# A change to a kernel

A Trainium2 kernel in raw Bass. Each change is traced through the code before it is run; then its result is given, and at the end why.

## The inputs

From the reference program:

~~~python
kernel_name = 'mk_adj_preln_d1_adj_r2_df2ebb'
_drawn_inputs = setup_inputs
def setup_inputs(seed: int=0):
    np.random.seed(seed)
    _w = jnp.asarray
    def _rec_inputs():
        import jax
        import jax.numpy as jnp
        _gk = jax.random.key(seed)
        x = -0.0001538 + 1 * jax.random.normal(jax.random.fold_in(_gk, 1), (32, 256, 384), jnp.float32)
        _a = jax.random.bernoulli(jax.random.fold_in(_gk, 2), 0.0625, (32, 256, 256))
        _a = jnp.logical_or(_a, jnp.eye(256, dtype=bool))
        adj = _a
        return (x, adj)
    x, adj = _rec_inputs()
    def _L0_gnn_setup():
        import jax, jax.numpy as jnp
        import numpy as np
        B, S, H = (4, 1024, 384)
        NUM_HEADS = 6
        HEAD_SIZE = H // NUM_HEADS
        NEG = -9000000000000000.0
        def _heads(x):
            b, s, _ = x.shape
            return x.reshape(b, s, NUM_HEADS, HEAD_SIZE).transpose(0, 2, 1, 3)
        key = jax.random.key(seed)
        ks = jax.random.split(key, 10)
        seq_inputs = jax.random.normal(ks[0], (B, S, H), dtype=jnp.float32)
        gm = jax.random.randint(ks[1], (B, S, S), 0, 2) > 0
        graph_mask = gm | jnp.eye(S, dtype=bool)[None]
        sc = 1.0 / np.sqrt(H)
        Wq = jax.random.normal(ks[2], (H, H), dtype=jnp.float32) * sc
        bq = jnp.zeros((H,), dtype=jnp.float32)
        Wk = jax.random.normal(ks[3], (H, H), dtype=jnp.float32) * sc
        bk = jnp.zeros((H,), dtype=jnp.float32)
        Wv = jax.random.normal(ks[4], (H, H), dtype=jnp.float32) * sc
        bv = jnp.zeros((H,), dtype=jnp.float32)
        Wf = jax.random.normal(ks[5], (H, H), dtype=jnp.float32) * sc
        bf = jnp.zeros((H,), dtype=jnp.float32)
        return {'seq_inputs': seq_inputs, 'Wq': Wq, 'bq': bq, 'Wk': Wk, 'bk': bk, 'Wv': Wv, 'bv': bv, 'Wf': Wf, 'bf': bf, 'graph_mask': graph_mask}
    _L0_gnn_all = _L0_gnn_setup()
    _L0_gnn_in = {k: v for k, v in _L0_gnn_all.items() if k in ('Wq', 'bq', 'Wk', 'bk', 'Wv', 'bv', 'Wf', 'bf')}
    del _L0_gnn_all
    return {'x': x, 'adj': adj, 'L0_gnn_Wq': _L0_gnn_in['Wq'], 'L0_gnn_bq': _L0_gnn_in['bq'], 'L0_gnn_Wk': _L0_gnn_in['Wk'], 'L0_gnn_bk': _L0_gnn_in['bk'], 'L0_gnn_Wv': _L0_gnn_in['Wv'], 'L0_gnn_bv': _L0_gnn_in['bv'], 'L0_gnn_Wf': _L0_gnn_in['Wf'], 'L0_gnn_bf': _L0_gnn_in['bf']}
def setup_inputs(seed=0):
    import zlib
    import numpy as np
    out = dict(_drawn_inputs(seed))
    spreads = {'L0_gnn_bq': (0.0, 0.8),
     'L0_gnn_bk': (0.0, 0.8),
     'L0_gnn_bv': (0.0, 0.1),
     'L0_gnn_bf': (0.0, 0.1)}
    factors = {}
    for name, (base, spread) in spreads.items():
        noise = np.random.default_rng([zlib.crc32(name.encode()), seed]).standard_normal(out[name].shape)
        drawn = base * np.exp(spread * noise) if base else spread * noise
        out[name] = jnp.asarray(drawn.astype(out[name].dtype))
    for name, factor in factors.items():
        out[name] = (out[name] * factor).astype(out[name].dtype)
    return out
~~~

## The kernel

This version passes the check below. Parts that the changes do not touch are left out, as marked.

~~~python
import math
from contextlib import ExitStack
import concourse.bass as bass
from concourse import mybir
F32 = mybir.dt.float32
F16 = mybir.dt.float16
I32 = mybir.dt.int32
ALU = mybir.AluOpType
ACT = mybir.ActivationFunctionType
AX_X = mybir.AxisListType.X
P = 128
HEADS = 6
# ... lines 13 to 21 left out
EXPONENT = 0x7F800000
WARM_UPS = 22
WARM_UPS_MORE = 14
FAR = 3.0e38
RING = 4
def gnn_attention(nc, x, adj, Wq, bq, Wk, bk, Wv, bv, Wf, bf, out):
    B, S, H = x.shape
    D = H // HEADS
    C = H // P
# ... lines 31 to 37 stand in the diff
    with ctx:
        def sb(name, shape, dt):
            return ctx.enter_context(nc.sbuf_tensor(name, shape, dt))
        def bank(name):
            return ctx.enter_context(nc.psum_tensor(name, [P, 512], F32))
        def sem(name):
            return ctx.enter_context(nc.semaphore(name))
        w_raw = sb("w_raw", [P, 4, C, H], F32)
        w_hi = sb("w_hi", [P, 4, C, H], F16)
        w_lo = sb("w_lo", [P, 4, C, H], F16)
# ... lines 48 to 51 left out
        bf_row = sb("bf_row", [1, H], F32)
        ones_row = sb("ones_row", [1, P], F32)
        bf_full = sb("bf_full", [P, H], F32)
# ... lines 55 to 72 left out
        x_in = [sb(f"x_in{p}", [P, QT, H], F32) for p in range(RING)]
        adj_in = [sb(f"adj_in{p}", [P, QT, S], adj.dtype) for p in range(2)]
        residual = [sb(f"residual{p}", [P, QT, H], F32) for p in range(RING)]
        mask = [sb(f"mask{p}", [P, QT, S], F32) for p in range(2)]
# ... lines 77 to 81 left out
        normed = sb("normed", [P, QT, H], F32)
        h_rows = sb("h_rows", [P, 2, C, QT, P], F16)
        h_cols = [sb(f"h_cols{p}", [P, 2, C, S], F16) for p in range(2)]
        qk32 = [sb(f"qk32_{j}", [P, 2, S], F32) for j in range(C)]
        split = [[sb(f"split{p}_{j}", [P, 4, S], F16) for j in range(C)] for p in range(2)]
        v_hi = [sb(f"v_hi{p}", [P, QT, HEADS, V1], F16) for p in range(2)]
        v_lo = [sb(f"v_lo{p}", [P, QT, HEADS, D], F16) for p in range(2)]
        logits = [sb(f"logits{u}", [P, 2, S], F32) for u in range(3)]
        least = [sb(f"least{u}", [P, 2], F32) for u in range(3)]
        raised = [sb(f"raised{u}", [P, 2], F32) for u in range(3)]
        probs = [sb(f"probs{u}", [P, 2, S], F32) for u in range(3)]
        p_rows = [sb(f"p_rows{u}", [P, 2, 2, S], F16) for u in range(UNITS)]
        p_cols = [sb(f"p_cols{u}", [P, 2, 2, QT, P], F16) for u in range(UNITS)]
        inv_sum = [sb(f"inv_sum{t}", [P, HEADS], F32) for t in range(QT)]
        context = [sb(f"context{t}", [P, HEADS, D], F32) for t in range(QT)]
# ... lines 97 to 110 stand in the diff
        adj_loaded = [sem(f"adj_loaded{p}") for p in range(2)]
        p_placed = [sem(f"p_placed{u}") for u in range(UNITS)]
        out_stored = [sem(f"out_stored{t}") for t in range(QT)]
        dve_chain = sem("dve_chain")
        pool_const = sem("pool_const")
        peak_ready = sem("peak_ready")
        peaks_spread = sem("peaks_spread")
        peaks_joined = sem("peaks_joined")
        pool_chain = sem("pool_chain")
# ... lines 120 to 136 left out
        h_hi_ready = sem("h_hi_ready")
        h_lo_ready = sem("h_lo_ready")
        h_placed = sem("h_placed")
        qk_ready = sem("qk_ready")
        qk32_ready = sem("qk32_ready")
        qk_hi_ready = sem("qk_hi_ready")
        qk_lo_ready = sem("qk_lo_ready")
        v_ready = sem("v_ready")
        v_hi_ready = sem("v_hi_ready")
        v_lo_ready = sem("v_lo_ready")
        scores_ready = sem("scores_ready")
        logits_ready = sem("logits_ready")
        probs_ready = sem("probs_ready")
        raised_ready = sem("raised_ready")
        p_hi_ready = sem("p_hi_ready")
        p_lo_ready = sem("p_lo_ready")
        pt_ready = sem("pt_ready")
        pt_hi_ready = sem("pt_hi_ready")
        pt_lo_ready = sem("pt_lo_ready")
        ctx_ready = sem("ctx_ready")
        inv_ready = sem("inv_ready")
        context_ready = sem("context_ready")
        ct_ready = sem("ct_ready")
        ct_hi_ready = sem("ct_hi_ready")
        ct_lo_ready = sem("ct_lo_ready")
        out_ready = sem("out_ready")
        result_ready = sem("result_ready")
        class Batch:
            def __init__(self, k):
                self.k, self.parity, self.slot = k, k % 2, k % RING
            def __add__(self, n):
                return Batch(self.k + n)
            def exists(self):
                return 0 <= self.k < B
            def count(self, per, extra=0):
                return self.k * per + extra
            def dma_count(self, buffers):
                return (self.k // buffers + 1) * 16
        def wait(eng, s, value):
# ... lines 176 to 190 stand in the diff
        def cycles(cycle):
            for k in range(1, B - 1):
                cycle(Batch(k))
        x_v = x.rearrange("b (t p) h -> b p t h", p=P)
        adj_v = adj.rearrange("b (t p) k -> b p t k", p=P)
        out_v = out.rearrange("b (t p) h -> b t p h", p=P)
        block = ctx.enter_context(nc.Block())
        @block.sync
        def _(sp):
# ... lines 200 to 203 left out
            def store(b, t):
                wait(sp, result_ready, b.count(2, t + 1))
                sp.dma_start(out_v[b.k, t], result[t][:]).then_inc(out_stored[t], 16)
            def transpose_probs(b, u):
                wait(sp, p_lo_ready, b.count(UNITS, u + 1))
# ... lines 209 to 231 left out
            def cycle(b):
                here, before, front = b.exists(), (b + -1).exists(), (b + 1).exists()
                if before:
                    transpose_probs(b + -1, 4)
                if (b + -2).exists():
                    store(b + -2, 0)
                if before:
                    transpose_probs(b + -1, 5)
                if here:
                    transpose_probs(b, 0)
                if (b + -2).exists():
                    store(b + -2, 1)
                if here and (b + 4).exists():
                    wait(sp, residual_ready, b.count(2, 2))
                    load_x(b + 4)
                if here:
                    transpose_probs(b, 1)
                if (b + 2).exists():
                    transpose_h(b + 2)
                if here:
                    transpose_probs(b, 2)
                if (b + 3).exists() and front:
                    wait(sp, mask_ready, (b + 1).count(2, 2))
                    load_adj(b + 3)
                if here:
# ... lines 257 to 267 left out
            def store_last(t):
                sp.wait_ge(result_ready, LAST.count(2, t + 1))
                sp.dma_start(out_v[LAST.k, t], normed[:, t]).then_inc(out_stored[t], 16)
            transpose_probs(PREV, 4)
            store(PREV + -1, 0)
            transpose_probs(PREV, 5)
            transpose_probs(LAST, 0)
            store(PREV + -1, 1)
            for u in (1, 2, 3):
                transpose_probs(LAST, u)
            store(PREV, 0)
            store(PREV, 1)
            store_last(0)
            store_last(1)
            for t in range(QT):
                sp.wait_ge(out_stored[t], 16 * (B + 1))
        @block.gpsimd
        def _(pool):
# ... lines 286 to 293 left out
            def make_mask(b):
                wait(pool, adj_loaded[b.parity], b.dma_count(2))
                wait(pool, logits_ready, (b + -1).count(2 * UNITS, 0))
# ... lines 297 to 303 left out
            def add_bias(b):
                wait(pool, x_loaded[b.slot], b.dma_count(RING))
                if (b + -RING).exists():
                    wait(pool, result_ready, (b + -RING).count(2, 2))
                for t in range(QT):
                    pool.tensor_tensor(residual[b.slot][:, t], x_in[b.slot][:, t], bf_full[:],
                                       ALU.add).then_inc(residual_ready, 1)
            def probs_lo(b, u):
                wait(pool, p_hi_ready, b.count(UNITS, u + 1))
                pool.tensor_tensor(p_rows[u][:, 1], probs[u % 3][:], p_rows[u][:, 0],
                                   ALU.subtract).then_inc(p_lo_ready, 1)
# ... lines 315 to 349 left out
            add_bias(Batch(0))
            probs_lo(Batch(0), 0)
            make_mask(Batch(1))
            probs_lo(Batch(0), 1)
            normalise(Batch(2))
            split_lo(Batch(1), 0)
            probs_lo(Batch(0), 2)
            split_lo(Batch(1), 1)
            probs_lo(Batch(0), 3)
            add_bias(Batch(1))
            probs_lo(Batch(0), 4)
            split_lo(Batch(1), 2)
            def cycle(b):
                here, before, front = b.exists(), (b + -1).exists(), (b + 1).exists()
                if before:
                    probs_lo(b + -1, 5)
                if (b + 2).exists():
                    normalise(b + 2)
                if here:
                    probs_lo(b, 0)
                if front:
# ... lines 371 to 386 stand in the diff
                    split_lo(b + 1, 2)
            cycles(cycle)
            def raise_last(u):
                pool.wait_ge(logits_ready, LAST.count(2 * UNITS, 2 * u + 2))
                pool.tensor_scalar(raised[u % 3][:], least[u % 3][:], P_RAISE, None, ALU.add).then_inc(raised_ready, 1)
            probs_lo(PREV, 5)
            raise_last(0)
            raise_last(1)
            probs_lo(LAST, 0)
            raise_last(2)
            probs_lo(LAST, 1)
            raise_last(3)
            probs_lo(LAST, 2)
            raise_last(4)
            probs_lo(LAST, 3)
            raise_last(5)
        @block.scalar
        def _(act):
            def exps(b, u):
                wait(act, p_lo_ready, b.count(UNITS, u - 2))
                wait(act, logits_ready, b.count(2 * UNITS, 2 * u + 2))
                act.activation(raised[u % 3][:], least[u % 3][:], ACT.Identity,
                               bias=p_raise[:, 0:1]).then_inc(raised_ready, 1)
                wait(act, raised_ready, b.count(UNITS, u + 1))
                for a in range(2):
                    act.activation(probs[u % 3][:, a], logits[u % 3][:, a], ACT.Exp,
                                   bias=raised[u % 3][:, a:a + 1], scale=-1.0).then_inc(probs_ready, 1)
            def probs_hi(b, u):
                wait(act, probs_ready, b.count(2 * UNITS, 2 * u + 2))
                act.activation(p_rows[u][:, 0], probs[u % 3][:], ACT.Copy).then_inc(p_hi_ready, 1)
            def h_hi_part(b):
                for n, (c0, c1, src) in enumerate(((0, 2, R_HT[0]), (2, 3, R_HT[1]))):
                    wait(act, ht_ready, b.count(2, n + 1))
                    act.activation(h_cols[b.parity][:, 0, c0:c1].rearrange("p c s -> p (c s)"),
                                   src[:, 0:(c1 - c0) * S], ACT.Relu).then_inc(h_hi_ready, 1)
# ... lines 422 to 427 left out
            def qk_full(b, j):
                wait(act, qk_ready, b.count(C, j + 1))
                for n in range(2):
                    act.activation(qk32[j][:, n], R_QK[j][:, n * S:(n + 1) * S], ACT.Identity,
                                   bias=qk_bias_s[:, n, j:j + 1], scale=qkv_ratio[:, n:n + 1])\
                       .then_inc(qk32_ready, 1)
            def v_hi_part(b, t):
                wait(act, v_ready, b.count(2, t + 1))
                act.activation(v_hi[b.parity][:, t, :, 0:D], R_V[t][:, 0:H].rearrange("p (h d) -> p h d", d=D),
# ... lines 437 to 443 stand in the diff
                               scale=w_scale(n)).then_inc(w_hi_ready, 1)
            def load_column(dst, src):
                act.dma_start(dst, src.rearrange("(c p) -> p c", p=P),
                              allow_slow_non_contiguous=True).then_inc(small_in, 16)
            load_column(qk_bias[:, 0], bq)
            load_column(qk_bias[:, 1], bk)
            load_column(bv_col[:], bv)
            act.dma_start(bf_row[:], bf.rearrange("(a n) -> a n", a=1)).then_inc(small_in, 16)
# ... lines 452 to 471 left out
            act.activation(bf_full[:], ctx_bank[:, 0:H], ACT.Copy).then_inc(bf_ready, 1)
            h_hi_part(Batch(1))
            exps(Batch(0), 0)
            probs_hi(Batch(0), 0)
            v_hi_part(Batch(0), 0)
            exps(Batch(0), 1)
            v_hi_part(Batch(0), 1)
            probs_hi(Batch(0), 1)
            qk_full(Batch(1), 0)
            exps(Batch(0), 2)
            probs_hi(Batch(0), 2)
            qk_full(Batch(1), 1)
            exps(Batch(0), 3)
            probs_hi(Batch(0), 3)
            qk_full(Batch(1), 2)
            h_hi_rows(Batch(2))
            exps(Batch(0), 4)
            probs_hi(Batch(0), 4)
            exps(Batch(0), 5)
            probs_hi(Batch(0), 5)
            v_hi_part(Batch(1), 0)
            act.wait_ge(scales_ready, 3)
            weights_hi(3)
            def cycle(b):
                here, before, front = b.exists(), (b + -1).exists(), (b + 1).exists()
                if here:
                    exps(b, 0)
                    probs_hi(b, 0)
                if here:
# ... lines 501 to 515 stand in the diff
                    exps(b, 3)
                    probs_hi(b, 3)
                if front:
                    qk_full(b + 1, 2)
                if here:
                    exps(b, 4)
                    probs_hi(b, 4)
                if before:
                    context_hi(b + -1, 1)
                if here:
                    exps(b, 5)
                    probs_hi(b, 5)
                if front:
                    v_hi_part(b + 1, 0)
            cycles(cycle)
            def exps_last(u):
                act.wait_ge(raised_ready, LAST.count(UNITS, u + 1))
                act.wait_ge(p_lo_ready, LAST.count(UNITS, u - 2))
                for a in range(2):
                    act.activation(probs[u % 3][:, a], logits[u % 3][:, a], ACT.Exp,
                                   bias=raised[u % 3][:, a:a + 1], scale=-1.0).then_inc(probs_ready, 1)
            def turned_hi(u, nth):
                act.wait_ge(pt_ready, nth)
                act.activation(p_cols[u][:, 0].rearrange("p a s q -> p (a s q)"), last_pt[u][:],
                               ACT.Copy).then_inc(pt_hi_ready, 1)
# ... lines 541 to 547 stand in the diff
            exps_last(1)
            probs_hi(LAST, 1)
            exps_last(2)
            probs_hi(LAST, 2)
            context_hi(PREV, 0)
            exps_last(3)
            probs_hi(LAST, 3)
            exps_last(4)
            exps_last(5)
            turned_hi(4, 1)
            context_hi(PREV, 1)
            turned_hi(5, 2)
            context_hi(LAST, 0)
            context_hi_last(UP_TO, 2)
            context_hi_last(FROM, 3)
        @block.vector
        def _(dve):
            chain = [0]
            def step(*instructions):
                for i in instructions:
                    i.then_inc(dve_chain, 1)
                chain[0] += len(instructions)
# ... lines 570 to 582 stand in the diff
                for n, (c0, c1, src) in enumerate(((0, 2, R_HT[0]), (2, 3, R_HT[1]))):
                    wait(dve, h_hi_ready, b.count(2, n + 1))
                    dve.scalar_tensor_tensor(
                        out=h_cols[b.parity][:, 1, c0:c1].rearrange("p c s -> p (c s)"), in0=src[:, 0:(c1 - c0) * S],
                        scalar=0.0, in1=h_cols[b.parity][:, 0, c0:c1].rearrange("p c s -> p (c s)"),
                        op0=ALU.max, op1=ALU.subtract).then_inc(h_lo_ready, 1)
            def h_lo_rows(b):
                for t in range(QT):
                    wait(dve, h_hi_ready, b.count(2, t + 1))
# ... lines 592 to 594 left out
            def qk_hi_part(b, j):
                wait(dve, qk32_ready, b.count(2 * C, 2 * j + 2))
                dve.tensor_copy(split[b.parity][j][:, 1:3], qk32[j][:]).then_inc(qk_hi_ready, 1)
            def v_lo_part(b, t):
                wait(dve, v_hi_ready, b.count(2, t + 1))
                dve.scalar_tensor_tensor(
                    out=v_lo[b.parity][:, t], in0=R_V[t][:, 0:H].rearrange("p (h d) -> p h d", d=D),
                    scalar=qkv_ratio[:, 2:3], in1=v_hi[b.parity][:, t, :, 0:D],
                    op0=ALU.mult, op1=ALU.subtract).then_inc(v_lo_ready, 1)
            def divide(b, t):
                wait(dve, ctx_ready, b.count(UNITS, C * (t + 1)))
                ctx_ps = ctx_of(b, t)
                dve.reciprocal(inv_sum[t][:], ctx_ps[:, :, D]).then_inc(inv_ready, 1)
                dve.wait_ge(inv_ready, b.count(2, t + 1))
                dve.tensor_tensor(context[t][:], ctx_ps[:, :, 0:D],
                                  inv_sum[t][:].unsqueeze(2).to_broadcast([P, HEADS, D]),
# ... lines 611 to 617 stand in the diff
                wait(dve, out_ready, b.count(2, t + 1))
                wait(dve, residual_ready, b.count(2, t + 1))
                wait(dve, out_stored[t], b.count(16, 16))
                dve.scalar_tensor_tensor(out=result[t][:], in0=out_of(b, t)[:, 0:H], scalar=out_unscale[:, 0:1],
                                         in1=residual[b.slot][:, t], op0=ALU.mult,
                                         op1=ALU.add).then_inc(result_ready, 1)
            def layer_stats(b, parts):
                if 0 in parts:
                    wait(dve, x_loaded[b.slot], b.dma_count(RING))
                for t in parts:
                    dve.bn_stats(out=stats[:, t], in_=x_in[b.slot][:, t]).then_inc(moments, 1)
# ... lines 629 to 647 left out
            def join_peaks(spread, cols, nth):
                dve.wait_ge(peaks_spread, nth)
                n = cols.stop - cols.start
                dve.tensor_reduce(peak_all[:, cols], spread[:, 0:n * P].rearrange("p (n q) -> p n q", n=n), AX_X,
                                  ALU.max).then_inc(peaks_joined, 1)
                dve.wait_ge(peaks_joined, nth)
            def weights_lo(n, nth, cols=slice(0, H)):
# ... lines 655 to 663 left out
            layer_stats(Batch(0), (0, 1))
# ... lines 665 to 676 left out
            join_peaks(peak_bank, slice(0, 4), 1)
            step(dve.tensor_scalar(qkv_bound[:, 0:2], peak_all[:, 0:2], LEAST, None, ALU.max),
                 dve.scalar_tensor_tensor(out=qkv_bound[:, 2:4], in0=peak_all[:, 0:2], scalar=float(H),
                                          in1=peak_all[:, 2:4], op0=ALU.mult, op1=ALU.add))
            step(dve.tensor_scalar(qkv_bound[:, 2:4], qkv_bound[:, 2:4], LEAST_QK, None, ALU.max))
            powers(slice(0, 4), qkv_bound, qkv_scale, qkv_unscale, 1)
# ... lines 683 to 686 left out
            layer_stats(Batch(1), (0,))
            qk_hi_part(Batch(0), 0)
            dve.wait_ge(w_in[2], 16)
            weight_peak(2, peak[:, 4:5]).then_inc(peak_ready, 1)
            qk_hi_part(Batch(0), 1)
            layer_stats(Batch(1), (1,))
            join_peaks(peak_bank, slice(4, 5), 2)
            step(dve.tensor_scalar(qkv_bound[:, 4:5], peak_all[:, 4:5], LEAST, None, ALU.max),
                 dve.tensor_scalar(qkv_bound[:, 5:6], peak_all[:, 4:5], float(H), LEAST, ALU.mult, ALU.max))
            powers(slice(4, 6), qkv_bound, qkv_scale, qkv_unscale, 2)
            layer_moments(Batch(1))
            step(dve.scalar_tensor_tensor(out=qkv_ratio[:, 2:3], in0=qkv_scale[:, 5:6], scalar=1.0 / H_SCALE,
                                          in1=qkv_unscale[:, 4:5], op0=ALU.mult, op1=ALU.mult))
# ... lines 700 to 706 stand in the diff
            mask_and_max(Batch(0), 0)
            mask_and_max(Batch(0), 1)
            h_lo_part(Batch(1))
            dve.wait_ge(w_in[3], 16)
            weight_peak(3, peak[:, 5:6]).then_inc(peak_ready, 1)
            v_lo_part(Batch(0), 0)
            mask_and_max(Batch(0), 2)
            v_lo_part(Batch(0), 1)
            layer_stats(Batch(2), (0, 1))
            layer_moments(Batch(2))
            mask_and_max(Batch(0), 3)
            qk_hi_part(Batch(1), 0)
            scale_output()
            mask_and_max(Batch(0), 4)
            qk_hi_part(Batch(1), 1)
            layer_stats(Batch(3), (0,))
            qk_hi_part(Batch(1), 2)
            mask_and_max(Batch(0), 5)
            h_lo_rows(Batch(2))
            layer_stats(Batch(3), (1,))
            layer_moments(Batch(3))
            def cycle(b):
                here, before, front = b.exists(), (b + -1).exists(), (b + 1).exists()
                if here:
                    mask_and_max(b, 0)
                if before:
                    divide(b + -1, 0)
                if here:
                    mask_and_max(b, 1)
# ... lines 736 to 751 stand in the diff
                    mask_and_max(b, 3)
                if before:
# ... lines 754 to 768 stand in the diff
                    finish(b + -1, 0)
                    context_lo(b + -1, 1)
            cycles(cycle)
            def turned_lo(u, nth):
                dve.wait_ge(pt_hi_ready, nth)
                dve.tensor_tensor(p_cols[u][:, 1].rearrange("p a s q -> p (a s q)"), last_pt[u][:],
                                  p_cols[u][:, 0].rearrange("p a s q -> p (a s q)"),
                                  ALU.subtract).then_inc(pt_lo_ready, 1)
            def divide_last(chunks, units, nth):
                h = slice(2 * chunks.start, 2 * chunks.stop)
                ctx_ps = ctx_of(LAST, 1)
                dve.wait_ge(ctx_ready, LAST.count(UNITS, units))
                dve.reciprocal(inv_sum[1][:, h], ctx_ps[:, h, D]).then_inc(inv_ready, 1)
                dve.wait_ge(inv_ready, LAST.count(2, nth))
                dve.tensor_tensor(context[1][:, h], ctx_ps[:, h, 0:D],
                                  inv_sum[1][:, h].unsqueeze(2).to_broadcast([P, h.stop - h.start, D]),
                                  ALU.mult).then_inc(context_ready, 1)
# ... lines 786 to 792 stand in the diff
                dve.wait_ge(out_ready, LAST.count(2, t + 1))
                dve.wait_ge(residual_ready, LAST.count(2, t + 1))
                dve.scalar_tensor_tensor(out=normed[:, t], in0=out_of(LAST, t)[:, 0:H], scalar=out_unscale[:, 0:1],
# ... lines 796 to 807 stand in the diff
            mask_and_max(LAST, 5)
            divide(PREV, 1)
            finish(PREV, 0)
            turned_lo(4, 1)
            context_lo(PREV, 1)
            divide(LAST, 0)
            turned_lo(5, 2)
            finish(PREV, 1)
            divide_last(UP_TO, 5, 2)
            context_lo(LAST, 0)
# ... lines 818 to 823 left out
        def _(pe):
# ... lines 825 to 828 left out
            def transpose_h(b):
                for t in range(QT):
                    wait(pe, norm_ready, b.count(2, t + 1))
                for n, (c0, c1, dst) in enumerate(((0, 2, R_HT[0]), (2, 3, R_HT[1]))):
                    for c in range(c0, c1):
                        for t in range(QT):
                            o = (c - c0) * S + t * P
                            mm = pe.transpose(dst[:, o:o + P], normed[:, t, c * P:(c + 1) * P], ident[:])
                    mm.then_inc(ht_ready, 1)
            def project_qk(b, j, parts=(0, 1)):
                if j == 0 and b.k < BY_PE:
                    wait(pe, h_lo_ready, b.count(2, 2))
                elif j == 0:
                    wait(pe, h_placed, (b.k - BY_PE + 1) * 16)
                if j == 0 and (b + -3).exists():
                    wait(pe, ct_lo_ready, (b + -3).count(2, 2))
                if j == 1 and (b + -1).exists():
                    wait(pe, v_lo_ready, (b + -1).count(2, 1))
                if j == 2 and (b + -1).exists():
                    wait(pe, v_lo_ready, (b + -1).count(2, 2))
                for n in parts:
                    if not (b + -1).exists():
                        pe.wait_ge(w_lo_ready, 2 * j + n + 1)
                    for c in range(C):
                        col = pair(j)
                        mm = three(R_QK[j][:, n * S:(n + 1) * S], w_hi[:, n, c, col], w_lo[:, n, c, col],
                                   h_cols[b.parity][:, 0, c], h_cols[b.parity][:, 1, c], c == 0, c == C - 1)
                if 1 in parts:
                    mm.then_inc(qk_ready, 1)
            def project_v(b, t, chunks=range(C)):
                if not (b + -1).exists():
                    pe.wait_ge(w_lo_ready, 7)
                    pe.wait_ge(ones_ready, 2)
                if 0 in chunks:
                    wait(pe, qk32_ready, b.count(2 * C, 4 + 2 * t))
                for c in chunks:
                    tok = slice(t * P, (t + 1) * P)
                    mm = three(R_V[t][:, 0:H], h_cols[b.parity][:, 0, c, tok], h_cols[b.parity][:, 1, c, tok],
# ... lines 867 to 885 stand in the diff
                t, j = u // C, u % C
                ctx_ps = ctx_of(b, t)
                if b.k == B - 1 and u >= 4:
                    pe.wait_ge(pt_lo_ready, u - 3)
                else:
                    wait(pe, p_placed[u], b.count(16, 16))
                if u == 0:
                    wait(pe, v_lo_ready, b.count(2, 2))
                if b.k == B - 1 and u == C:
                    pe.wait_ge(context_ready, b.count(2, 0))
                elif j == 0 and b.k != B - 1:
                    wait(pe, context_ready, b.count(2, t))
                for a in range(2):
                    h = 2 * j + a
                    for s in range(QT):
                        hi, lo = p_cols[u][:, 0, a, s], p_cols[u][:, 1, a, s]
                        vh, vl = v_hi[b.parity][:, s, h], v_lo[b.parity][:, s, h]
                        pe.matmul(ctx_ps[:, h], hi, vh, start=(s == 0), stop=False)
                        pe.matmul(ctx_ps[:, h, 0:D], hi, vl, start=False, stop=False)
                        mm = pe.matmul(ctx_ps[:, h], lo, vh, start=False, stop=(s == QT - 1))
# ... lines 906 to 923 stand in the diff
                mm.then_inc(out_ready, 1)
            pe.wait_ge(dve_chain, 1)
            for _ in range(WARM_UPS):
                pe.matmul(ring[2][:, 0:P], zeros[:], zeros[:], start=True, stop=True)
            def spread_peaks(bank, cols):
                for n in range(cols.start, cols.stop):
                    o = (n - cols.start) * P
                    mm = pe.transpose(bank[:, o:o + P], peak[:, n:n + 1].to_broadcast([P, P]), ident[:])
                mm.then_inc(peaks_spread, 1)
            pe.wait_ge(pool_const, 5)
            transpose_h(Batch(0))
            pe.wait_ge(peak_ready, 4)
            spread_peaks(peak_bank, slice(0, 4))
            for _ in range(WARM_UPS_MORE):
                pe.matmul(ring[2][:, 0:P], zeros[:], zeros[:], start=True, stop=True)
            for j in range(C):
                project_qk(Batch(0), j)
# ... lines 941 to 947 stand in the diff
            pe.wait_ge(w_in[3], 16)
            for c in range(C):
                mm = pe.matmul(ctx_bank[:, 0:H], bv_wide[:, c], w_raw[:, 3, c], start=False, stop=(c == C - 1))
            mm.then_inc(bias_ps_ready, 1)
# ... lines 952 to 965 stand in the diff
            apply_probs(Batch(0), 1)
            project_v(Batch(1), 1)
# ... lines 968 to 975 stand in the diff
                    elif here:
                        apply_probs(b, u - LAG)
                attend(0)
                if (b + -2).exists():
                    project_out(b + -2, 1)
                attend(1)
                if front:
                    project_qk(b + 1, 0)
                attend(2)
                if before:
                    transpose_context(b + -1, 0)
                if front:
                    project_qk(b + 1, 1)
                attend(3)
                if front:
# ... lines 991 to 994 left out
                if before:
                    project_out(b + -1, 0)
                if front:
                    project_v(b + 1, 0, (0,))
                attend(5)
                if before:
                    transpose_context(b + -1, 1)
                if front:
                    project_v(b + 1, 0, (1, 2))
                    project_v(b + 1, 1)
            cycles(cycle)
            def turn_probs(u):
# ... lines 1007 to 1013 stand in the diff
                        o = (a * QT + n) * P
                        mm = pe.transpose(last_pt[u][:, o:o + P], probs[u % 3][:, a, n * P:(n + 1) * P], ident[:])
                mm.then_inc(pt_ready, 1)
# ... lines 1017 to 1041 stand in the diff
            transpose_context(PREV, 1)
            turn_probs(4)
            apply_probs(LAST, 1)
            turn_probs(5)
            apply_probs(LAST, 2)
            project_out(PREV, 1)
            transpose_context(LAST, 0)
            apply_probs(LAST, 3)
            apply_probs(LAST, 4)
# ... lines 1051 to 1073 left out
~~~

## The check

Each version is built for the chip and then run in the instruction-level simulator with its race detector on. The run must end, and the outputs must be finite and agree with the reference within bounds. A version can fail by a data race, a semaphore race, a deadlock, NaN or inf, wrong values, a read of memory that it has not written, or a refusal by the build. The simulator fills memory that was never written with NaN and refuses most reads of bytes that still belong to an earlier tile.

## Change 1, to the kernel above

~~~diff
--- before.py
+++ after.py
@@ -31,7 +31,7 @@
     QT = S // P
     V1 = D + 1
     UNITS = QT * C
-    GROUPS = UNITS // 2
+    GROUPS = UNITS // C
     LAG = 4
     assert D * 2 == P and QT == 2 and C == 3 and B % 2 == 0
     ctx = ExitStack()
@@ -97,14 +97,13 @@
         ct_hi = [sb(f"ct_hi{t}", [P, C, P], F16) for t in range(QT)]
         ct_lo = [sb(f"ct_lo{t}", [P, C, P], F16) for t in range(QT)]
         result = [sb(f"result{t}", [P, H], F32) for t in range(QT)]
-        score_bank = [bank("scores0"), bank("scores1")]
-        peak_bank = bank("peaks")
+        score_bank = [bank(f"scores{n}") for n in range(3)]
+        peak_bank = score_bank[2]
         ctx_bank = bank("ctx")
         ring = [bank(f"ring{n}") for n in range(4)]
         R_HT = ring[0:2]
         R_QK = [ring[0], ring[3], ring[2]]
         R_V = [ring[3], ring[2]]
-        R_CT = [ring[1], ring[0]]
         w_in = [sem(f"w_in{n}") for n in range(4)]
         small_in = sem("small_in")
         x_loaded = [sem(f"x_loaded{p}") for p in range(RING)]
@@ -176,15 +175,24 @@
             if value > 0:
                 eng.wait_ge(s, value)
         LAST, PREV = Batch(B - 1), Batch(B - 2)
-        last_pt = {4: ring[2], 5: score_bank[0]}
+        last_pt = {4: ring[2], 5: score_bank[2]}
         UP_TO, FROM = slice(0, 2), slice(2, 3)
+        def score_of(u, a):
+            n, column = ((1, 0), (2, 0), (0, 0), (2, S), (0, S), (1, S))[u % C * 2 + a]
+            return score_bank[n][:, column:column + S]
         def out_of(b, t):
-            return ring[3] if t == 1 and b.k >= B - 2 else ring[1]
+            return ring[2] if t == 1 and b.k == B - 1 else ring[1]
+        def ct_of(b, t):
+            return (score_bank[0] if b.k == B - 1 else ring[1]) if t == 0 else ring[0]
         def ctx_of(b, t):
-            bank = peak_bank if b.k == B - 1 and t == 0 else ctx_bank
+            bank = ring[3] if b.k == B - 1 and t == 0 else ctx_bank
             return bank[:, 0:HEADS * V1].rearrange("p (h d) -> p h d", h=HEADS)
         def pair(j):
             return slice(j * P, (j + 1) * P)
+        def scored(b, u):
+            if b.k == 0:
+                return (1, 1, 2, 3, 3, 3)[u]
+            return 3 + (b.k - 1) * GROUPS + u // C + 1
         def w_scale(n):
             return f_scale[:, 0:1] if n == 3 else qkv_scale[:, W_COL[n]:W_COL[n] + 1]
         BY_PE = 2
@@ -371,16 +379,14 @@
                     make_mask(b + 1)
                 if here:
                     probs_lo(b, 1)
+                    probs_lo(b, 2)
                 if front:
                     split_lo(b + 1, 0)
-                if here:
-                    probs_lo(b, 2)
+                    add_bias(b + 1)
                 if front:
                     split_lo(b + 1, 1)
                 if here:
                     probs_lo(b, 3)
-                if front:
-                    add_bias(b + 1)
                 if here:
                     probs_lo(b, 4)
                 if front:
@@ -437,7 +443,7 @@
                                ACT.Copy, scale=qkv_ratio[:, 2:3]).then_inc(v_hi_ready, 1)
             def context_hi(b, t):
                 wait(act, ct_ready, b.count(2, t + 1))
-                act.activation(ct_hi[t][:].rearrange("p c q -> p (c q)"), R_CT[t][:, 0:H],
+                act.activation(ct_hi[t][:].rearrange("p c q -> p (c q)"), ct_of(b, t)[:, 0:H],
                                ACT.Copy).then_inc(ct_hi_ready, 1)
             def weights_hi(n, cols=slice(0, H)):
                 act.activation(w_hi[:, n, :, cols], w_raw[:, n, :, cols], ACT.Copy,
@@ -501,15 +507,15 @@
                     v_hi_part(b, 1)
                     exps(b, 1)
                     probs_hi(b, 1)
+                if here:
+                    exps(b, 2)
+                    probs_hi(b, 2)
+                if before:
+                    context_hi(b + -1, 0)
                 if front:
                     qk_full(b + 1, 0)
                 if (b + 2).exists():
                     h_hi_rows(b + 2)
-                if before:
-                    context_hi(b + -1, 0)
-                if here:
-                    exps(b, 2)
-                    probs_hi(b, 2)
                 if front:
                     qk_full(b + 1, 1)
                 if here:
@@ -541,7 +547,7 @@
             def context_hi_last(chunks, nth):
                 act.wait_ge(ct_ready, LAST.count(2, nth))
                 act.activation(ct_hi[1][:, chunks].rearrange("p c q -> p (c q)"),
-                               R_CT[1][:, chunks.start * P:chunks.stop * P], ACT.Copy).then_inc(ct_hi_ready, 1)
+                               ct_of(LAST, 1)[:, chunks.start * P:chunks.stop * P], ACT.Copy).then_inc(ct_hi_ready, 1)
             exps_last(0)
             probs_hi(LAST, 0)
             v_hi_part(LAST, 1)
@@ -570,13 +576,13 @@
                 dve.wait_ge(dve_chain, chain[0])
             def mask_and_max(b, u):
                 t, j = u // C, u % C
-                wait(dve, scores_ready, b.count(GROUPS, u // 2 + 1))
+                wait(dve, scores_ready, scored(b, u))
                 if u == 0:
                     wait(dve, mask_ready, b.count(2, 2))
                 wait(dve, probs_ready, b.count(2 * UNITS, 2 * u - 4))
                 for a in range(2):
                     dve.tensor_tensor_reduce(
-                        out=logits[u % 3][:, a], in0=score_bank[a][:, u % 2 * S:(u % 2 + 1) * S],
+                        out=logits[u % 3][:, a], in0=score_of(u, a),
                         in1=mask[b.parity][:, t], scale=logit_unscale[:, 0:1], scalar=FAR,
                         op0=ALU.add, op1=ALU.min, accum_out=least[u % 3][:, a:a + 1]).then_inc(logits_ready, 1)
             def h_lo_part(b):
@@ -611,7 +617,7 @@
                                   ALU.mult).then_inc(context_ready, 1)
             def context_lo(b, t):
                 wait(dve, ct_hi_ready, b.count(2, t + 1))
-                dve.tensor_tensor(ct_lo[t][:].rearrange("p c q -> p (c q)"), R_CT[t][:, 0:H],
+                dve.tensor_tensor(ct_lo[t][:].rearrange("p c q -> p (c q)"), ct_of(b, t)[:, 0:H],
                                   ct_hi[t][:].rearrange("p c q -> p (c q)"),
                                   ALU.subtract).then_inc(ct_lo_ready, 1)
             def finish(b, t):
@@ -700,7 +706,7 @@
             qk_hi_part(Batch(0), 2)
             weights_lo(2, 7)
             def scale_output():
-                join_peaks(peak_bank, slice(5, 6), 3)
+                join_peaks(ring[1], slice(5, 6), 3)
                 step(dve.tensor_scalar(f_bound[:], peak_all[:, 5:6], LEAST, None, ALU.max))
                 powers(slice(0, 1), f_bound, f_scale, f_unscale, 3)
                 step(dve.tensor_tensor(out_unscale[:], qkv_unscale[:, 5:6], f_unscale[:], ALU.mult))
@@ -736,16 +742,17 @@
                 if (b + -2).exists():
                     finish(b + -2, 1)
                 if here:
+                    mask_and_max(b, 2)
                     v_lo_part(b, 0)
                     v_lo_part(b, 1)
                 if b.k == 1:
                     weights_lo(3, 8)
-                if here:
-                    mask_and_max(b, 2)
+                if before:
+                    context_lo(b + -1, 0)
                 if front:
                     qk_hi_part(b + 1, 0)
-                if before:
-                    context_lo(b + -1, 0)
+                if (b + 3).exists():
+                    layer_stats(b + 3, (0,))
                 if (b + 2).exists():
                     h_lo_rows(b + 2)
                 if here:
@@ -754,15 +761,13 @@
                     divide(b + -1, 1)
                 if front:
                     qk_hi_part(b + 1, 1)
-                if (b + 3).exists():
-                    layer_stats(b + 3, (0,))
                 if here:
                     mask_and_max(b, 4)
-                if front:
-                    qk_hi_part(b + 1, 2)
                 if (b + 3).exists():
                     layer_stats(b + 3, (1,))
                     layer_moments(b + 3)
+                if front:
+                    qk_hi_part(b + 1, 2)
                 if here:
                     mask_and_max(b, 5)
                 if before:
@@ -786,7 +791,7 @@
             def context_lo_last(chunks, nth):
                 dve.wait_ge(ct_hi_ready, LAST.count(2, nth))
                 dve.tensor_tensor(ct_lo[1][:, chunks].rearrange("p c q -> p (c q)"),
-                                  R_CT[1][:, chunks.start * P:chunks.stop * P],
+                                  ct_of(LAST, 1)[:, chunks.start * P:chunks.stop * P],
                                   ct_hi[1][:, chunks].rearrange("p c q -> p (c q)"),
                                   ALU.subtract).then_inc(ct_lo_ready, 1)
             def finish_last(t):
@@ -796,12 +801,12 @@
                                          in1=residual[LAST.slot][:, t], op0=ALU.mult,
                                          op1=ALU.add).then_inc(result_ready, 1)
             mask_and_max(LAST, 0)
+            divide(PREV, 0)
             mask_and_max(LAST, 1)
-            divide(PREV, 0)
+            mask_and_max(LAST, 2)
             finish(PREV + -1, 1)
             v_lo_part(LAST, 0)
             v_lo_part(LAST, 1)
-            mask_and_max(LAST, 2)
             mask_and_max(LAST, 3)
             context_lo(PREV, 0)
             mask_and_max(LAST, 4)
@@ -867,19 +872,18 @@
                                w_hi[:, 2, c], w_lo[:, 2, c], c == 0, c == C - 1)
                 if C - 1 in chunks:
                     mm.then_inc(v_ready, 1)
-            def scores(b, g):
-                for u in (2 * g, 2 * g + 1):
+            def scores(b, units):
+                for u in units:
                     if u < C:
                         wait(pe, qk_hi_ready, b.count(C, u + 1))
                         wait(pe, qk_lo_ready, b.count(C, u + 1))
-                wait(pe, logits_ready, b.count(2 * UNITS, 4 * g))
-                for u in (2 * g, 2 * g + 1):
+                wait(pe, logits_ready, b.count(2 * UNITS, 2 * units[0]))
+                for u in units:
                     t, tile = u // C, split[b.parity][u % C]
                     for n, (q, k) in enumerate(((1, 2), (1, 3), (0, 2))):
                         for a in range(2):
                             own = slice(D * a, D * a + D)
-                            mm = pe.matmul(score_bank[a][:, u % 2 * S:(u % 2 + 1) * S],
-                                           tile[own, q, t * P:(t + 1) * P], tile[own, k],
+                            mm = pe.matmul(score_of(u, a), tile[own, q, t * P:(t + 1) * P], tile[own, k],
                                            start=(n == 0), stop=(n == 2))
                 mm.then_inc(scores_ready, 1)
             def apply_probs(b, u):
@@ -906,18 +910,22 @@
                 mm.then_inc(ctx_ready, 1)
             def transpose_context(b, t):
                 wait(pe, context_ready, b.count(2, t + 1))
-                if t == 0 and (b + -1).exists():
-                    wait(pe, result_ready, (b + -1).count(2, 2 if b.k < B - 1 else 1))
+                if t == 0 and b.k == B - 1:
+                    pe.wait_ge(logits_ready, b.count(2 * UNITS, 2 * UNITS))
+                elif t == 0 and (b + -1).exists():
+                    wait(pe, result_ready, (b + -1).count(2, 2))
                 if t == 1 and (b + 2).exists():
                     wait(pe, qk32_ready, (b + 2).count(2 * C, 2))
                 for c in range(C):
-                    mm = pe.transpose(R_CT[t][:, c * P:(c + 1) * P],
+                    mm = pe.transpose(ct_of(b, t)[:, c * P:(c + 1) * P],
                                       context[t][:, 2 * c:2 * c + 2].rearrange("p h d -> p (h d)"), ident[:])
                 mm.then_inc(ct_ready, 1)
             def project_out(b, t):
                 wait(pe, ct_lo_ready, b.count(2, t + 1))
-                if t == 1 and b.k < B - 2:
+                if t == 1:
                     wait(pe, result_ready, b.count(2, 1))
+                elif b.k == B - 1:
+                    pe.wait_ge(result_ready, PREV.count(2, 2))
                 for c in range(C):
                     mm = three(out_of(b, t)[:, 0:H], ct_hi[t][:, c], ct_lo[t][:, c],
                                w_hi[:, 3, c], w_lo[:, 3, c], c == 0, c == C - 1)
@@ -941,7 +949,8 @@
             pe.wait_ge(peak_ready, 5)
             pe.wait_ge(peaks_joined, 1)
             spread_peaks(peak_bank, slice(4, 5))
-            scores(Batch(0), 0)
+            pe.wait_ge(peaks_joined, 2)
+            scores(Batch(0), (0, 1))
             pe.wait_ge(small_in, 64)
             pe.matmul(ctx_bank[:, 0:H], ones_row[:], bf_row[:], start=True, stop=False)
             pe.wait_ge(wide_ready, C)
@@ -952,14 +961,13 @@
             transpose_h(Batch(1))
             project_v(Batch(0), 0)
             project_v(Batch(0), 1)
-            scores(Batch(0), 1)
+            scores(Batch(0), (2,))
             project_qk(Batch(1), 0)
             pe.wait_ge(peak_ready, 6)
-            pe.wait_ge(peaks_joined, 2)
-            spread_peaks(peak_bank, slice(5, 6))
+            spread_peaks(ring[1], slice(5, 6))
             project_qk(Batch(1), 1)
+            scores(Batch(0), (3, 4, 5))
             project_qk(Batch(1), 2)
-            scores(Batch(0), 2)
             pe.wait_ge(bf_ready, 1)
             apply_probs(Batch(0), 0)
             project_v(Batch(1), 0)
@@ -968,8 +976,8 @@
             def cycle(b):
                 here, before, front = b.exists(), (b + -1).exists(), (b + 1).exists()
                 def attend(u):
-                    if here and u % 2 == 0:
-                        scores(b, u // 2)
+                    if here and u % C == 0:
+                        scores(b, range(u, u + C))
                     if u < LAG:
                         if before:
                             apply_probs(b + -1, UNITS - LAG + u)
@@ -1007,7 +1015,7 @@
                 if u == 4:
                     pe.wait_ge(v_lo_ready, LAST.count(2, 2))
                 else:
-                    pe.wait_ge(logits_ready, LAST.count(2 * UNITS, 2 * UNITS))
+                    pe.wait_ge(logits_ready, LAST.count(2 * UNITS, 2 * UNITS - 2))
                 for a in range(2):
                     pe.wait_ge(probs_ready, LAST.count(2 * UNITS, 2 * u + a + 1))
                     for n in range(QT):
@@ -1017,25 +1025,23 @@
             def transpose_context_last(chunks, nth):
                 pe.wait_ge(context_ready, LAST.count(2, nth))
                 for c in range(chunks.start, chunks.stop):
-                    mm = pe.transpose(R_CT[1][:, c * P:(c + 1) * P],
+                    mm = pe.transpose(ct_of(LAST, 1)[:, c * P:(c + 1) * P],
                                       context[1][:, 2 * c:2 * c + 2].rearrange("p h d -> p (h d)"), ident[:])
                 mm.then_inc(ct_ready, 1)
             def project_out_last(chunks, nth):
                 pe.wait_ge(ct_lo_ready, LAST.count(2, nth))
-                pe.wait_ge(result_ready, PREV.count(2, 2))
                 for c in range(chunks.start, chunks.stop):
                     mm = three(out_of(LAST, 1)[:, 0:H], ct_hi[1][:, c], ct_lo[1][:, c],
                                w_hi[:, 3, c], w_lo[:, 3, c], c == 0, c == C - 1)
                 if chunks.stop == C:
                     mm.then_inc(out_ready, 1)
-            scores(LAST, 0)
+            scores(LAST, range(0, C))
             apply_probs(PREV, 2)
             project_out(PREV + -1, 1)
             apply_probs(PREV, 3)
-            scores(LAST, 1)
             transpose_context(PREV, 0)
             apply_probs(PREV, 4)
-            scores(LAST, 2)
+            scores(LAST, range(C, UNITS))
             apply_probs(PREV, 5)
             project_out(PREV, 0)
             apply_probs(LAST, 0)
~~~

### Trace

**1. Hunks in order** (S=256, QT=2, C=3, UNITS=6, D=64, B=32)
- `GROUPS` becomes 6//3 = 2.
- PSUM: three score banks, `peak_bank` aliases `scores2`, `R_CT` goes. Total 3+1+4 = 8 banks, as before.
- Helpers: `last_pt[5]` moves to `scores2`; new `score_of`, `ct_of`, `scored`; `out_of(LAST,1)` is `ring[2]`, else `ring[1]`; `ctx_of(LAST,0)` is `ring[3]`.
- Pool cycle: `probs_lo(b,2)` and `add_bias` move earlier.
- ACT: `ct_of` reads; `exps(b,2)` and `context_hi` move ahead of `qk_full(b+1,0)`.
- DVE: `mask_and_max` uses `scored` and `score_of`; third `join_peaks` reads `ring[1]`; cycle and tail reordered.
- PE: `scores` takes unit lists; waits change in `transpose_context`, `project_out`, `turn_probs`, `project_out_last`; prologue and tail reordered.

**2. Score layout.** For j = u%3, the pairs (a=0, a=1) are: j0 (bank1 col 0, bank2 col 0), j1 (bank0 col 0, bank2 col 256), j2 (bank0 col 256, bank1 col 256). The six regions are disjoint. Can one `start=True` spoil an open group? The Trainium skill, "PSUM — Partial Sum Buffer", states that a first matmul clears the written-bits of its whole bank, not the data. Within a unit the two open groups sit in different banks, and each unit's group closes at n=2 before the next unit starts. Sums stay intact.

**3. Row tiles in one bank.** `own = slice(D*a, D*a+D)` puts a=0 on rows 0-63 and a=1 on rows 64-127: two row tiles. Before the change `score_bank[a]` gave each row tile its own bank. Now bank0 takes only a=0, bank2 only a=1, but bank1 takes a=0 at j0 and a=1 at j2. The same page states that different row tiles may not write one bank at the same time and that software must synchronise them. In `scores(b, range(u, u + C))` the order is j0 (bank1 a=0, three times), j1, j2 (bank1 a=1).
Which waits lie between? `wait(pe, qk_hi_ready, ...)` and `wait(pe, logits_ready, ...)` all stand before the matmul loop, and the only increment is `mm.then_inc(scores_ready, 1)` on the last matmul. Between the last j0 write to bank1 and the first j2 a=1 write there are 1+6+1 = 8 matmuls and no semaphore. Six come earlier in bank0 and bank2 as unit j1. The Trainium skill, "TensorE: Matmul & The Clock Gate", states that matmuls start and end in program order, while different row groups overlap. The eight matmuls alternate row groups: four use rows 0-63 after the last bank1 a=0 write, so that write has left its row group long before j2 a=1 starts. The permuted table evidently provides this spacing, but spacing is not a semaphore. The hazard is formally open and physically distant; the Trainium skill does not say how a detector counts it.
Across calls, j2 a=1 followed by j0 a=0 is ordered through `logits_ready`.

**4. `scores_ready` counts.** Batch 0 increments three times: (0,1), (2,), (3,4,5), matching (1,1,2,3,3,3). Batch 1: 3+0+1 = 4 for u<3, 5 for u≥3. Batch 31: 3+60+1 = 64 and 65. PE issues two calls per batch; these agree. PE's `logits_ready ≥ 12k + 2*units[0]` means all previous reads are done: batch 0 unit 2 waits for 4, (3,4,5) for 6, batch 5 group 1 for 66. DVE never reads a score bank while PE writes.

**5. Peaks in `scores2` and `ring[1]`.** `pe.wait_ge(peaks_joined, 2)` precedes `scores(Batch(0),(0,1))`, closing the overwrite. The third spread writes `ring[1]`, which is `R_HT[1]`, read by `h_hi_part` and `h_lo_part` of batch 1. `project_qk(Batch(1),0)` waits `h_lo_ready ≥ 4` just before. The next `ring[1]` writer, `transpose_context(0,0)`, waits `context_ready`, which comes from `divide` on DVE after `join_peaks` completed its own `peaks_joined` wait.

**6. Prologue progress.** `scores(0,(3,4,5))` needs `mask_and_max(0,2)`, which needs `scored`=2, issued earlier. `project_qk(1,1)` needs `v_lo_part(0,0)`, on DVE before `mask_and_max(0,2)`. `project_qk(1,2)` overwrites `ring[2]` after `v_lo_ready ≥ 2`. ACT `qk_full(1,2)` follows `exps(0,3)`, and `mask_and_max(0,3)` needs only the third call. No cycle.

**7. Steady cycle.** PE order: scores group 0, `project_out(b-2,1)`, `project_qk(b+1,0)`, `transpose_context(b-1,0)`, `project_qk(b+1,1)`, scores group 1. DVE `finish(b-2,1)` needs `project_out(b-2,1)`, whose `ct_lo_ready` came last cycle. `context_lo(b-1,0)` needs ACT `context_hi`, which needs the transpose, which needs `divide(b-1,0)` and `finish(b-2,1)`, both earlier on DVE. ACT `exps(b,2)` needs `p_lo_ready ≥ 6k`, the first Pool item. `project_qk(b+1,1)` needs `v_lo_part(b,0)`, now after `mask_and_max(b,2)`, which waits on `probs_ready ≥ 12k` only.
`ring[0]`: `qk_full(b+1,0)` still precedes `transpose_context(b-1,1)` through `qk32_ready`. `h_hi_rows(b+2)` waits on lines left out. Pool `add_bias(b+1)` needs `result_ready` of batch b-3, long done; SP's `load_x` counts are unchanged. `split_lo` is left out; its position after `probs_lo(b,2)` needs `probs_hi(b,2)`, now early on ACT. Does `qk_full(b+1,j)` overwrite `qk32[j]` early? It moved later only.

**8. Tail banks.**
- `out_of(PREV,1)` is `ring[1]`: the wait `result_ready ≥ 61` now applies to every t=1, so `finish(PREV,0)` has read it. DVE issues that before `context_lo(PREV,1)`.
- `project_out(PREV,0)` overwrites `ct_of(PREV,0)` after `ct_lo_ready`.
- `ctx_of(LAST,0)` is `ring[3]` = `R_V[0]`; `apply_probs` u=0 waits `v_lo_ready ≥ 64`. Its reader `divide(LAST,0)` waits `ctx_ready`.
- `ct_of(LAST,0)` is `scores0`, last read by unit 5 a=0; the wait is `logits_ready ≥ 384`.
- `last_pt[5]` is `scores2`, read by units 3 and 4 at a=1, not by unit 5 (banks 0 and 1). The wait 372+10 = 382 covers unit 4, and the `probs_ready` wait for unit 5 implies its logits too.
- `project_out(LAST,0)` writes `ring[1]` after `result_ready ≥ 62`.
- `out_of(LAST,1)` is `ring[2]` = `last_pt[4]`, read by `turned_hi(4)` and `turned_lo(4)`. `apply_probs(LAST,4)` waits `pt_lo_ready ≥ 1` earlier, and `ct_lo_ready` comes later on DVE. The dropped `result_ready` wait guarded `ring[3]`, no longer the target.
- `ring[0]` for `ct_of(LAST,1)`: `project_out(PREV,1)` waited on `ct_lo_ready ≥ 62`. Lines 1051 to 1073 are left out.

**9. Tail progress.** `transpose_context(PREV,0)` now needs `result_ready ≥ 60`, from `finish(29,1)`, which needs `project_out(29,1)`, issued earlier, and sits before `mask_and_max(LAST,3)`. `scores(LAST,3..5)` needs `logits_ready ≥ 378`, given by `mask_and_max(LAST,2)`. `divide(PREV,0)` needs `apply_probs(PREV,2)`, directly after the first scores. All resolve.

**10. Weighing.** Counts, aliases and orders close on printed waits. One item has no semaphore: bank1 written by both row tiles inside one `scores` call. It is separated only by the eight matmuls between and in-order execution, and it arises on every three-unit call from `scores(Batch(0),(3,4,5))` on. The rule asks software to synchronise such writes, and no printed line does so, where the passing version avoided sharing altogether. With nothing else failing, the forecast is a PSUM bank conflict on `scores1`, with a pass the close alternative.

Verdict before the run: it fails with a data race (chance of passing: 42 in 100).

### Result

The version failed with a data race.

~~~text
PsumBankConflict: PSUM bank conflict (core 0): PE WRITE(scores1) and the earlier PE WRITE(scores1) both use PSUM bank 1, partitions 0-31, and nothing orders them: the earlier instruction is PE instruction #189 and engine PE is only synchronized with PE instructions through #147. PSUM collision: two Tensor Engine matmuls from different row tiles (stationary operands at SBUF partitions 0 and 64, tiling mode 64x128) write the same PSUM bank quadrant (partitions 0-127 and 0-127) without ordering. The PE array runs different row tiles of one tiling mode concurrently; on trn2 this is NRT error 1004 (PSUM_COLLISION) at 4 or more fp32 columns per matmul and silently wrong sums at 1-2 columns.
Prior Instruction I-6601 :  PE Matmult out=[dt.float32@scores1_set:[[512, 128], [1, 256]]] in=[dt.float16@split0_0_set+512:[[1024, 64], [1, 256]], dt.float16@split0_0_set+128:[[1024, 64], [1, 128]]] start_tensor_calc=False stop_tensor_calc=True tile_size=(64, 128) tile_position=(0, 0) 
Current Instruction I-6610 :  PE Matmult out=[dt.float32@scores1_set+256:[[512, 128], [1, 256]]] in=[dt.float16@split0_2_set+66048:[[1024, 64], [1, 256]], dt.float16@split0_2_set+65920:[[1024, 64], [1, 128]]] start_tensor_calc=True stop_tensor_calc=False tile_size=(64, 128) tile_position=(64, 0) 
~~~

## Trying a fix

Step 3 found this fault: I-6601 and I-6610 are unit 3, `a=0`, and unit 5, `a=1`, of `scores(Batch(0), (3, 4, 5))`, sharing `scores1` from operand partitions 0 and 64. A PE semaphore must order unit j0 before j2; three banks cannot hold six regions unmixed.

~~~diff
--- before.py
+++ after.py
@@ -145,4 +145,5 @@
         v_lo_ready = sem("v_lo_ready")
         scores_ready = sem("scores_ready")
+        score_rows_done = sem("score_rows_done")
         logits_ready = sem("logits_ready")
         probs_ready = sem("probs_ready")
@@ -881,4 +882,6 @@
                 for u in units:
                     t, tile = u // C, split[b.parity][u % C]
+                    if u % C == C - 1:
+                        wait(pe, score_rows_done, b.count(QT, t + 1))
                     for n, (q, k) in enumerate(((1, 2), (1, 3), (0, 2))):
                         for a in range(2):
@@ -886,4 +889,6 @@
                             mm = pe.matmul(score_of(u, a), tile[own, q, t * P:(t + 1) * P], tile[own, k],
                                            start=(n == 0), stop=(n == 2))
+                    if u % C == 0:
+                        mm.then_inc(score_rows_done, 1)
                 mm.then_inc(scores_ready, 1)
             def apply_probs(b, u):
~~~

Units 0 and 3 each add one, so units 2 and 5 wait for 2k+1 and 2k+2, and the counted matmul follows the last `a=0` write to `scores1`. No call ends on unit 0 or 3, so no matmul carries two increments. Between calls `logits_ready` orders the reverse direction. The wait needs only earlier PE work, so it adds no deadlock. One more semaphore is used; the main risk is a hidden fault in the reordered tail or in left-out lines. Chance of passing: 78 in 100.

The patched version passed the check.

The run confirms that ordering unit j0 before j2 on `scores1` closes the reported fault; the patched version was not run on a chip. The patch cures it, and gives up the overlap there. It orders slightly more than needed: the wait also holds unit j2's first `a=0` matmul, into `scores0`, and the increment also covers j0's last `a=1` matmul. The printed code shows no other place to mend.

## Why change 1 failed

The Trainium skill, "PSUM — Partial Sum Buffer", leaves it to software to synchronise different row tiles that write one bank; queue order is not enough. Before the change `score_bank[a]` gave each row tile its own bank. A true overlap gives error 1004 on trn2; whether writes eight matmuls apart overlap on a chip is unsettled.

The trace in hindsight. Step 3 decided it, and step 10 named the call. The doubt over spacing is settled for the checker: between two row tiles of one tiling mode that write the same bank quadrant, queue order alone counts for nothing. "has left its row group long before" was an inference, not run on a chip.

Some wording elsewhere is false but harmless. Step 6, "needs only the third call": `mask_and_max(0,3)` also waits for `probs_ready` ≥ 2. Step 7, "`probs_ready ≥ 12k` only": `mask_and_max(b,2)` also waits for `scores_ready` ≥ 2k+2. Step 9, "now needs `result_ready ≥ 60`": `transpose_context(PREV,0)` waited for 60 before the change too.

Steps 7 and 8 rested partly on left-out lines (`h_hi_rows`, `split_lo`, the tail's end). The patched version keeps those orders and passed, so no second fault showed.

To carry over. When a change reassigns PSUM banks for matmuls whose operands start at different partitions (0 and 64), list which row tile writes each bank. Where two row tiles of one tiling mode write the same quadrant of a bank, check for an order from the earlier matmul's completion to the later one, by a wait, direct or through another engine as with `logits_ready`, or by an explicit drain, since matmuls in between are not an ordering.
